# A change to a kernel

A Trainium2 kernel in raw Bass. Each change is traced through the code before it is run; then its result is given, and at the end why.

## The inputs

From the reference program:

~~~python
kernel_name = 'mk_seq_preln_d2_jaxref_r8_5db1d4'
~~~

The reference program's inputs, by name, type and shape:

~~~text
L0_attn_x: float32 [4, 512, 256]
L0_attn_Wq: float32 [256, 256]
L0_attn_bq: float32 [256]
L0_attn_Wkv: float32 [32, 256]
L0_attn_bkv: float32 [32]
L0_ffn_gate_w: float32 [2, 256]
L0_ffn_w_gate: float32 [2, 1024, 256]
L0_ffn_w_up: float32 [2, 1024, 256]
L0_ffn_w_down: float32 [2, 256, 1024]
L1_attn_W_xproj: float32 [48, 256]
L1_attn_W_dt: float32 [256, 32]
L1_attn_b_dt: float32 [256]
L1_attn_A_log: float32 [256, 8]
L1_attn_D_param: float32 [256]
L1_ffn_gate_w: float32 [64, 256]
L1_ffn_w_gate: float32 [64, 256, 176]
L1_ffn_w_up: float32 [64, 256, 176]
L1_ffn_w_down: float32 [64, 176, 256]
L1_ffn_sh_gate: float32 [352, 256]
L1_ffn_sh_up: float32 [352, 256]
L1_ffn_sh_down: float32 [256, 352]
~~~

## The kernel

This version passes the check below. Parts that the changes do not touch are left out, as marked.

~~~python
from contextlib import ExitStack
import concourse.bass as bass
from concourse import mybir
F32 = mybir.dt.float32
U32 = mybir.dt.uint32
I32 = mybir.dt.int32
ALU = mybir.AluOpType
ACT = mybir.ActivationFunctionType
AX = mybir.AxisListType.X
P = 128
B, L, D = 4, 512, 256
N = B * L
J = L // P
K = D // P
H, HD = 16, 16
QKV = D + 2 * HD
FF = 1024
HALF = FF // 512
S0 = J + 1
SLOTS = S0 * P
STEPS = S0 * HALF
NS = 8
R = D // 8
GROUP = 2
GROUPS = K * NS // GROUP
PER_CHUNK = GROUPS // K
# ... lines 27 to 45 left out
NEWTON = 3
LN = 3 * J + 3 + 3 * NEWTON
AT_DIFF, AT = 4, 9
RT_SEL, RT_DIFF, RT = J + 1, J + 2, J + 11
# ... lines 50 to 55 left out
ROUNDS = CAP // 8
RD = 2 * ROUNDS + 1
class Ring:
    def __init__(self, slots):
        self.slots, self.k, self.wide = slots, 0, False
    def next(self, uses=1):
        k = self.k
        self.free_at = k - (0 if self.wide else 1)
        self.wide = uses > 1
        self.k += uses
        return k % self.slots, k
    def so_far(self):
        return self.k
def wait_from_one(eng, sem, count):
    if not isinstance(count, int) or count > 0:
        eng.wait_ge(sem, count)
def wait_apart(eng, passed, *waits):
    for sem, value in waits:
        wait_from_one(eng, sem, value)
    if any(not isinstance(v, int) for _, v in waits):
        eng.sem_inc(passed, 1)
def build(nc, x, wq_t, bq, wkv_t, bkv, gate0, wg0_t, wu0_t, wd0_t, wx_t, wdt_t, b_dt, a_log, d_par,
          gate1_t, wgu1, wd1, shg_t, shu_t, shd_t, out):
    with ExitStack() as ctx:
        def sb(name, shape, dt=F32):
            return ctx.enter_context(nc.sbuf_tensor(name, shape, dt))
        def ps(name):
            return ctx.enter_context(nc.psum_tensor(name, [P, 512], F32))
        def sem(name):
            return ctx.enter_context(nc.semaphore(name))
        x_res = sb("x_res", [P, B * J, D])
        ident = sb("ident", [P, P])
        before_me = sb("before_me", [P, P])
        ones = sb("ones", [P, P])
        tok_local = sb("tok_local", [P, J])
        last_slot = sb("last_slot", [P, J])
        tok_value = sb("tok_value", [P, B * J])
        tile_thr = sb("tile_thr", [1, S0])
# ... lines 94 to 100 stand in the diff
        dn0 = big[:, 2 * K * 2 * FF:].rearrange("p (e c d) -> p e c d", e=2, c=8)
        front_sizes = dict(xn_f=J * D, front_t=K * S0 * P, xn_t=K * J * P, act_buf=4 * 512, mix=J * D, xs=S0 * D)
        front_area = sb("front_area", [P, sum(front_sizes.values())])
# ... lines 104 to 108 left out
        scan_sizes = dict(hs=HS_RING * GROUP * L, d_a=2 * GROUP * L, delta=K * L, sp_z=K * L, d_diag=K * P)
# ... lines 110 to 123 left out
        w_x = sb("w_x", [P, K, R + 2 * NS])
        w_dt = sb("w_dt", [R, D])
        bdt_col = sb("bdt_col", [P, K])
        a_col = sb("a_col", [P, K, NS])
# ... lines 128 to 140 left out
        xs_t = front_t.rearrange("p (k j t) -> p k j t", k=K, j=S0)
        act_buf = in_front["act_buf"]
        h0 = act_buf[:, 0:1024].rearrange("p (s f) -> p s f", s=2)
        h0_t = act_buf[:, 1024:2048].rearrange("p (s f) -> p s f", s=2)
# ... lines 145 to 154 stand in the diff
        qkv = xf[:, :, 0:QKV]
        back_t = sb("back_t", [P, K, J, P])
# ... lines 157 to 163 stand in the diff
        delta = in_scan["delta"].rearrange("p (c l) -> p c l", c=K)
        d_a = in_scan["d_a"].rearrange("p (i n l) -> p i n l", i=2, n=GROUP)
        hs = in_scan["hs"].rearrange("p (i n l) -> p i n l", i=HS_RING, n=GROUP)
# ... lines 167 to 176 left out
        work = sb("work", [CAP, CAP + L])
# ... lines 178 to 180 left out
        idx_get, idx_put = (att_s[:].rearrange("p r n -> p (r n)")[:, n:n + PAIRS].bitcast(U32)
# ... lines 182 to 200 left out
        turn_ps = [ps("turn_ps0"), ps("turn_ps1")]
        ssm_ps = ps("ssm_ps")
        misc_ps = ps("misc_ps")
# ... lines 204 to 210 stand in the diff
        part_rows = nc.dram_tensor("part_rows", (PART_ROWS, D), F32).ap()
        part_of = part_rows[0:PER_TOKEN * N, :].rearrange("(i p r) d -> i p (r d)", p=P, r=PER_TOKEN)[:, :, D:D + part_size]
        x_loaded = [sem(f"x_loaded{b}") for b in range(B)]
        w_attn_loaded = sem("w_attn_loaded")
        w_ffn_loaded = sem("w_ffn_loaded")
        w_ssm_loaded = sem("w_ssm_loaded")
        w_tail_loaded = sem("w_tail_loaded")
        pool_consts = sem("pool_consts")
# ... lines 219 to 224 stand in the diff
        misc_moved = sem("misc_moved")
        gap_ready = sem("gap_ready")
# ... lines 227 to 232 left out
        ln_steps = [sem(f"ln_steps{i}") for i in range(4)]
        attn_steps = sem("attn_steps")
        attn_exp = sem("attn_exp")
# ... lines 236 to 242 stand in the diff
        x_after_ffn = sem("x_after_ffn")
        bc_stored = sem("bc_stored")
# ... lines 245 to 262 left out
        table_stored = sem("table_stored")
# ... lines 264 to 279 left out
        part_loaded = [sem(f"part_loaded{i}") for i in range(TILES)]
        parts_summed = sem("parts_summed")
# ... lines 282 to 305 stand in the diff
        def in_stage(uses, name, s):
            if uses is MISCS and name == "ffn":
                return 1 if s >= 3 and s % HALF == 1 else 0
            return 0 if name == "ffn" and s == 0 else uses.get(name, 0)
# ... lines 310 to 328 stand in the diff
        block = ctx.enter_context(nc.Block())
        @block.sync
        def _(sp):
            _, misc, _, _ = rings()
            def row(v, n):
                return v.rearrange("(o n) -> o n", o=1).broadcast_to([P, n])
            xv = x.rearrange("(t p) d -> p t d", p=P)
# ... lines 336 to 343 stand in the diff
                for g, w in ((0, wg0_t), (1, wu0_t)):
                    sp.dma_start(gu0[:, e, :, g, :], w[e].rearrange("(k p) f -> p k f", p=P)
                                 ).then_inc(w_ffn_loaded, 16)
                sp.dma_start(dn0[:, e, :, :], wd0_t[e].rearrange("(c p) d -> p c d", p=P)).then_inc(w_ffn_loaded, 16)
            for b in range(1, B):
# ... lines 349 to 357 left out
            sp.dma_start(w_shd[:, 0:2, :], shd_t[0:256, :].rearrange("(c p) d -> p c d", p=P)).then_inc(w_tail_loaded, 16)
            sp.dma_start(w_shd[0:SH_ROWS[2], 2, :], shd_t[256:FSH, :]).then_inc(w_tail_loaded, 16)
# ... lines 360 to 366 stand in the diff
                sp.dma_start(ysorted_dram.rearrange("(s p) d -> p s d", p=P), xs).then_inc(ys_stored, 16)
            def ssm_proj(b, _):
                _, use = misc.next(1 + K)
                wait_apart(sp, passed["sp"], (misc_moved, use + 1))
                sp.dma_start(bc_dram, x_dbl[R:R + 2 * NS, :]).then_inc(bc_stored, 16)
                wait_apart(sp, passed["sp"], (bc_stored, (b + 1) * 16))
                wait_apart(sp, passed["sp"], (hc_ready, b * GROUPS))
                sp.dma_start(bc[:].rearrange("p n l -> p (n l)"),
                             bc_dram.rearrange("(o n) l -> o (n l)", o=1).broadcast_to([P, 2 * NS * L])
                             ).then_inc(bc_loaded, 16)
            def places(b, _):
                wait_apart(sp, passed["sp"], (scores_copied, b + 1))
                sp.dma_start(table[0:N, :].rearrange("(b j p) d -> p b j d", b=B, p=P)[:, b, :, :],
                             xf[:]).then_inc(table_stored, 16)
            def ssm_exp(b, _):
                for j in range(J):
                    sp.dma_start(part_of[b * J + j].rearrange("p (r d) -> p r d", r=TOPK),
                                 zeros[:, 0:D].unsqueeze(1).broadcast_to([P, TOPK, D])).then_inc(parts_clear, 16)
            def weights(p):
                if p < AHEAD_IN_BIG:
                    sp.wait_ge(y_copied, B * S0)
                elif p < AHEAD_EARLY:
                    sp.wait_ge(x_after_ffn, B * J)
                elif p < RING - 1:
                    sp.wait_ge(group_summed, B * GROUPS)
                elif p < RING:
                    sp.wait_ge(hc_ready, B * GROUPS)
# ... lines 394 to 397 left out
            def weights_ahead(b, _):
                for p in range(AHEAD_EARLY):
                    weights(p)
            def weights_more(b, _):
# ... lines 402 to 404 left out
            run(sp, dict(ffn_load=ffn_load, ffn_out=ffn_out, ssm_proj=ssm_proj, ssm_exp=ssm_exp, places=places,
                         weights_ahead=weights_ahead, weights_more=weights_more),
                [(misc, MISCS, ("ssm_proj",))])
# ... lines 408 to 415 left out
        def _(pool):
            nc.gpsimd.memset(zeros[:], 0.0).then_inc(pool_consts, 1)
            nc.gpsimd.memset(ones[:], 1.0).then_inc(pool_consts, 1)
# ... lines 419 to 422 left out
            nc.gpsimd.affine_select(out=before_me[:], in_=ones[:], compare_op=ALU.is_gt, fill=0.0, base=0,
                                    pattern=[[1, P]], channel_multiplier=-1).then_inc(pool_consts, 1)
            for dst, pattern, base, mult in ((tok_local[:], [[P, J]], 0, 1),
                                             (last_slot[:], [[-P, J]], SLOTS - 1, -1),
                                             (tok_value[:], [[-PER_TOKEN * L, B], [TOPK - PER_TOKEN * P, J]],
                                              PER_TOKEN * N, -PER_TOKEN),
                                             (tile_thr[:], [[-P, S0]], L, 0),
# ... lines 430 to 452 stand in the diff
            def fetch(p):
                pool.indirect_dma_start(xg[p % ROW_RING], None, table,
                                        bass.IndirectOffsetOnAxis(idx_get[:, p:p + 1], 0)
# ... lines 456 to 461 stand in the diff
                    fetch(p)
            run(pool, dict(route_slots=route_slots, ffn_out=ffn_out, gates=gates, tables=tables))
            for p in range(PAIRS):
                pool.wait_ge(yo_halves, 2 * (p + 1))
                pool.indirect_dma_start(part_rows, bass.IndirectOffsetOnAxis(idx_put[:, p:p + 1], 0),
# ... lines 467 to 470 left out
        def _(pe):
            turn, misc, gu, _ = rings()
            expert_of, gu_use, h_use = {}, {}, {}
            def transposes(blocks, *ready):
                slot, use = turn.next()
                wait_apart(pe, passed["pe"], (turn_moved, use - 1), *ready)
# ... lines 477 to 484 left out
            def attn_turn(b, _):
                if b == 0:
                    pe.wait_ge(pool_consts, 10)
                    pe.wait_ge(w_attn_loaded, 16 * 5)
                pe.wait_ge(ln_steps[0], (b + 1) * LN)
                turn_tiles(xn_f, J)
            def attn_qkv(b, j):
                _, use = misc.next()
# ... lines 493 to 499 stand in the diff
                _, use = misc.next()
                wait_from_one(pe, misc_moved, use)
                pe.matmul(misc_ps[:, 0:J], before_me[:], rt[:, 6, 0:J], start=True, stop=True)
                pe.matmul(misc_ps[:, J:2 * J], ones[:], rt[:, 6, 0:J], start=True, stop=True).then_inc(misc_filled, 1)
            def ffn_in(b, _):
                if b == 0:
# ... lines 506 to 512 stand in the diff
                j, half = s // HALF, s % HALF
                slot, use = gu.next()
                gu_use[s] = use
                wait_from_one(pe, gu_used, gu.free_at)
                for g, bank in ((0, gate_ps[slot]), (1, up_ps[slot])):
                    for k in range(K):
                        mm = pe.matmul(bank[:], xs_t[:, k, j, :],
                                       gu0[:, expert_of[j], k, g, half * 512:(half + 1) * 512],
# ... lines 521 to 526 left out
            def down(b, j):
                _, use = misc.next()
                pe.wait_ge(turn_moved, h_use[j * HALF + HALF - 1] + 1)
                wait_apart(pe, passed["pe"], (misc_moved, use))
                for half in range(HALF):
                    for c in range(4):
                        mm = pe.matmul(misc_ps[:, 0:D], h0_t[:, half, c * P:(c + 1) * P],
                                       dn0[:, expert_of[j], half * 4 + c, :],
                                       start=(half == 0 and c == 0), stop=(half == HALF - 1 and c == 3))
                mm.then_inc(misc_filled, 1)
            def ffn(b, s):
# ... lines 538 to 542 left out
            def ffn_tail(b, _):
                turn_h(b, STEPS - 1)
                down(b, S0 - 1)
            def ssm_in(b, _):
                pe.wait_ge(w_ssm_loaded, 16 * 5)
                pe.wait_ge(ln_steps[2], (b + 1) * LN)
                turn_tiles(xn_s, J)
            def ssm_proj(b, _):
                _, use = misc.next()
                pe.wait_ge(misc_moved, use)
                for k in range(K):
                    mm = pe.matmul(misc_ps[0:R + 2 * NS, :], w_x[:, k, :], y_fm[:, k, :],
                                   start=(k == 0), stop=(k == K - 1))
                mm.then_inc(misc_filled, 1)
                for c in range(K):
                    _, use = misc.next()
                    pe.wait_ge(misc_moved, use)
                    pe.matmul(misc_ps[:], w_dt[:, c * P:(c + 1) * P], x_dbl[0:R, :], start=True, stop=True
                              ).then_inc(misc_filled, 1)
            def sum_states(b, g):
                c = g // PER_CHUNK
                if b == 0 and g == 0:
                    pe.wait_ge(diag_ready, K)
                if g % PER_CHUNK == 0:
                    wait_from_one(pe, y_moved, b * K + c)
                    pe.matmul(ssm_ps[:], d_diag[:, c, :], y_fm[:, c, :], start=True, stop=False)
                pe.wait_ge(hc_ready, b * GROUPS + g + 1)
                for n in range(GROUP):
                    mm = pe.matmul(ssm_ps[:], ident[:], hs[:, g % HS_RING, n, :], start=False,
# ... lines 572 to 580 stand in the diff
                for j0 in range(0, J, 2):
                    transposes([((jj * K + c) * P, P, P, y_fm[:, c, (j0 + jj) * P:(j0 + jj + 1) * P])
                                for jj in range(2) for c in range(K)])
            def gates_in(b, _):
                pe.wait_ge(w_tail_loaded, 16 * 5)
                pe.wait_ge(ln_steps[3], (b + 1) * LN)
                turn_tiles(xf, J)
            def gates(b, _):
                _, use = misc.next()
                pe.wait_ge(misc_moved, use)
                for j in range(J):
                    for k in range(K):
                        mm = pe.matmul(misc_ps[:, j * E:(j + 1) * E], gate_t[:, k, j, :], w_g1[:, k, :],
                                       start=(k == 0), stop=(k == K - 1))
                mm.then_inc(misc_filled, 1)
            def places(b, _):
                transposes([(j * P, P, E, marked[:, j, 0:E]) for j in range(J)], (top_steps, (b + 1) * TOP))
            def shared_mm(b, m):
                rows = SH_ROWS[m]
                slot, use = gu.next(2 if m == 2 else 1)
# ... lines 601 to 610 left out
            def shared_out(b, h):
                pe.wait_ge(gu_used, shared_used[b])
                _, use = misc.next()
                pe.wait_ge(misc_moved, use)
# ... lines 615 to 620 left out
            def tables(b, _):
# ... lines 622 to 624 left out
            run(pe, dict(attn_turn=attn_turn, attn_qkv=attn_qkv, route_slots=route_slots, ffn_in=ffn_in, ffn=ffn,
                         ffn_tail=ffn_tail, ssm_in=ssm_in, ssm_proj=ssm_proj, ssm=ssm, ssm_skip=ssm_skip,
                         ssm_out=ssm_out, gates_in=gates_in, gates=gates, places=places, shared_mm=shared_mm, shared_out=shared_out, tables=tables))
# ... lines 628 to 680 left out
        def _(act):
            act.preload_act_table_set("exp_and_others")
            turn, misc, gu, _ = rings()
            def move_turned(out_ap, of_bank):
                slot, use = turn.next()
                act.wait_ge(turn_filled, use + 1)
                nc.scalar.copy(out_ap, of_bank(turn_ps[slot])).then_inc(turn_moved, 1)
# ... lines 688 to 692 left out
            def attn_turn(b, _):
                move_tiles(xn_attn_t, J)
            def attn_qkv(b, j):
                _, use = misc.next()
                act.wait_ge(misc_filled, use + 1)
                wait_from_one(act, attn_steps, b * AT)
                wait_from_one(act, table_stored, 16 * (b - 2))
                nc.scalar.copy(qkv[:, j, :], misc_ps[:, 0:QKV]).then_inc(misc_moved, 1)
                if j == J - 1:
                    act.wait_ge(misc_moved, use + 1)
                    act.sem_inc(qkv_copied, 1)
            def attn_score(b, _):
                act.wait_ge(attn_steps, b * AT + AT_DIFF)
                nc.scalar.activation(att_s[:, 3, :], att_s[:, 2, :], ACT.Exp, scale=HD ** -0.5).then_inc(attn_exp, 1)
            def route_gate(b, _):
                act.wait_ge(route_steps, b * RT + RT_DIFF)
                nc.scalar.activation(rt[:, 3, 0:J], rt[:, 2, 0:J], ACT.Exp).then_inc(route_exp, 1)
            def ffn_in(b, _):
                move_tiles(xs_t, S0)
            def half_tanh(rows, uses):
                slot, use = gu.next(uses)
                act.wait_ge(gu_filled, use + uses)
# ... lines 715 to 719 left out
            def move_y(b, j):
                _, use = misc.next()
                act.wait_ge(misc_filled, use + 1)
                nc.scalar.copy(xs[:, j, :], misc_ps[:, 0:D]).then_inc(misc_moved, 1)
                act.wait_ge(misc_moved, use + 1)
                act.sem_inc(y_copied, 1)
            def ffn(b, s):
# ... lines 727 to 731 left out
            def ffn_tail(b, _):
                move_h(STEPS - 1)
                move_y(b, S0 - 1)
            def ssm_in(b, _):
# ... lines 736 to 738 left out
                move_tiles(back_t, J)
            def ssm_proj(b, _):
# ... lines 741 to 747 stand in the diff
                    act.wait_ge(misc_filled, use + 1)
                    nc.scalar.activation(sp_z[:, c, :], misc_ps[:], ACT.Identity, bias=bdt_col[:, c:c + 1]
                                         ).then_inc(misc_moved, 1)
                act.wait_ge(misc_moved, use + 1)
                act.sem_inc(z_copied, 1)
            def ssm_exp(b, _):
# ... lines 754 to 761 left out
            def ssm_delta(b, _):
# ... lines 763 to 767 left out
            def ssm(b, g):
                c, n0 = g // (NS // GROUP), g % (NS // GROUP) * GROUP
                if g == 0:
# ... lines 771 to 777 stand in the diff
                    nc.scalar.activation(d_a[:, g % 2, n, 1:L], delta[:, c, 1:L], ACT.Exp,
                                         scale=a_col[:, c, n0 + n:n0 + n + 1]).then_inc(da_ready, 1)
            def move_sum(b, c):
                act.wait_ge(group_summed, b * GROUPS + (c + 1) * PER_CHUNK)
                nc.scalar.copy(y_fm[:, c, :], ssm_ps[:]).then_inc(y_moved, 1)
            def ssm_skip(b, _):
                move_sum(b, K - 1)
            def gates_in(b, _):
                move_tiles(gate_t, J)
            def gates(b, _):
                _, use = misc.next()
                act.wait_ge(misc_moved, use + 1)
                nc.scalar.activation(sc[:], sc[:], ACT.Exp).then_inc(gate_exp, 1)
            def places(b, _):
                wait_from_one(act, round_steps, b * RD)
                act.wait_ge(dve_consts, 4)
                move_turned(work[:, CAP:CAP + L], lambda bank: bank[0:E, :])
            def shared_mm(b, m):
                half_tanh(SH_ROWS[m], 2 if m == 2 else 1)
            def tables(b, _):
                move_turned(ids_t, lambda bank: bank[:, 0:E])
            run(act, dict(attn_turn=attn_turn, attn_qkv=attn_qkv, attn_score=attn_score, route_gate=route_gate, ffn_in=ffn_in, ffn=ffn,
                          ffn_tail=ffn_tail, ssm_in=ssm_in, ssm_proj=ssm_proj, ssm_exp=ssm_exp, ssm_delta=ssm_delta, ssm=ssm,
                          ssm_skip=ssm_skip, gates_in=gates_in, gates=gates, places=places, shared_mm=shared_mm,
                          tables=tables),
                [(misc, MISCS, ("attn_qkv", "ssm_proj", "gates", "ffn", "ffn_tail")), (turn, TURNS, ("attn_turn", "ffn_in", "ffn", "ffn_tail", "ssm_in", "gates_in", "places", "tables"))])
            def move_rows(p):
                act.wait_ge(xg_turned, p + 1)
                nc.scalar.copy(xg_t[:, p % 2, :, :], turn_ps[0][:, 0:K * P].rearrange("p (k t) -> p k t", k=K)
# ... lines 807 to 827 left out
        def _(dve):
            turn, misc, gu, silu_ring = rings()
            tt, ts, stt = nc.vector.tensor_tensor, nc.vector.tensor_scalar, nc.vector.scalar_tensor_tensor
            reduce, recip = nc.vector.tensor_reduce, nc.vector.reciprocal
            def wide(ap, n):
                return ap.unsqueeze(2).broadcast_to([P, ap.shape[1], n])
            def norm(n, b, dst):
# ... lines 835 to 837 left out
                wait_apart(dve, passed["dve"], (s, b * LN + J))
                for j in range(J):
                    nc.vector.bn_aggr(mv[:, j, :], ln_st[n][:, j, :]).then_inc(s, 1)
                dve.wait_ge(s, b * LN + 2 * J)
                ts(w[:, 0, :], mv[:, :, 1], EPS, None, ALU.add).then_inc(s, 1)
                dve.wait_ge(s, b * LN + 2 * J + 1)
                v, t, r = (w[:, row, :] for row in range(3))
                ts(t.bitcast(I32), v.bitcast(I32), 1, None, ALU.logical_shift_right).then_inc(s, 1)
                dve.wait_ge(s, b * LN + 2 * J + 2)
                ts(r.bitcast(I32), t.bitcast(I32), -1.0, float(HALF_EXPONENT), ALU.mult, ALU.add).then_inc(s, 1)
                for step in range(NEWTON):
                    dve.wait_ge(s, b * LN + 2 * J + 3 + 3 * step)
                    tt(t, r, r, ALU.mult).then_inc(s, 1)
                    dve.wait_ge(s, b * LN + 2 * J + 4 + 3 * step)
                    stt(out=t, in0=t, scalar=-0.5, in1=v, op0=ALU.mult, op1=ALU.mult).then_inc(s, 1)
                    dve.wait_ge(s, b * LN + 2 * J + 5 + 3 * step)
                    stt(out=r, in0=t, scalar=1.5, in1=r, op0=ALU.add, op1=ALU.mult).then_inc(s, 1)
                dve.wait_ge(s, b * LN + 2 * J + 3 + 3 * NEWTON)
# ... lines 856 to 858 left out
            def attn_in(b, _):
# ... lines 860 to 869 left out
            def attn_score(b, _):
# ... lines 871 to 873 left out
                tt(w4, q4, k4, ALU.mult).then_inc(attn_steps, 1)
                dve.wait_ge(attn_steps, b * AT + 1)
                reduce(score, mix.rearrange("p j (h d) -> p (j h) d", h=H), AX, ALU.add).then_inc(attn_steps, 1)
                dve.wait_ge(attn_steps, b * AT + 2)
                reduce(best, score.unsqueeze(2), AX, ALU.max).then_inc(attn_steps, 1)
                dve.wait_ge(attn_steps, b * AT + 3)
                tt(diff, score, best, ALU.subtract).then_inc(attn_steps, 1)
            def attn_add(b, _):
                v4 = qkv[:, :, D + HD:QKV].unsqueeze(2).broadcast_to([P, J, H, HD])
                dve.wait_ge(attn_exp, b + 1)
                reduce(den, ex.unsqueeze(2), AX, ALU.add).then_inc(attn_steps, 1)
                dve.wait_ge(attn_steps, b * AT + 5)
                recip(rec, den).then_inc(attn_steps, 1)
                dve.wait_ge(attn_steps, b * AT + 6)
                tt(prob, ex, rec, ALU.mult).then_inc(attn_steps, 1)
                dve.wait_ge(attn_steps, b * AT + 7)
                tt(w4, v4, prob.rearrange("p (j h) -> p j h", j=J).unsqueeze(3).broadcast_to([P, J, H, HD]),
                   ALU.mult).then_inc(attn_steps, 1)
                dve.wait_ge(attn_steps, b * AT + 8)
                xb = x_res[:, bass.ds(b * J, J), :]
                tt(xb, xb, mix, ALU.add).then_inc(attn_steps, 1)
                wait_apart(dve, passed["dve"], (attn_steps, (b + 1) * AT))
            def route_gate(b, _):
                norm(1, b, xn_f)
                dve.wait_ge(ln_steps[1], (b + 1) * LN)
                s = route_steps
                if b == 0:
                    dve.wait_ge(w_attn_loaded, 16 * 5)
                    tt(g0_row[:, 1, :], g0_row[:, 1, :], g0_row[:, 0, :], ALU.subtract).then_inc(gap_ready, 1)
                    dve.wait_ge(gap_ready, 1)
                gap = rt[:, 0, 0:J]
                for j in range(J):
                    nc.vector.tensor_tensor_reduce(out=mix[:, j, :], in0=xn_f[:, j, :], in1=g0_row[:, 1, :],
                                                   scale=1.0, scalar=0.0, op0=ALU.mult, op1=ALU.add,
                                                   accum_out=rt[:, 0, j:j + 1]).then_inc(s, 1)
                dve.wait_ge(s, b * RT + J)
                ts(rt[:, 6, 0:J], gap, 0.0, None, ALU.is_gt).then_inc(s, 1)
                stt(out=rt[:, 2, 0:J], in0=gap, scalar=-1.0, in1=gap, op0=ALU.mult, op1=ALU.min).then_inc(s, 1)
            def route_slots(b, _):
                s = route_steps
# ... lines 914 to 920 stand in the diff
                dve.wait_ge(misc_moved, use + 1)
                nc.vector.tensor_tensor_scan(rt[:, 8, 0:J], ones[:, 0:J], rt[:, 7, J:2 * J], 0.0,
                                             ALU.mult, ALU.add).then_inc(s, 1)
                tt(rt[:, 9, 0:J], rt[:, 7, 0:J], rt[:, 7, J:2 * J], ALU.subtract).then_inc(s, 1)
                tt(rt[:, 10, 0:J], rt[:, 6, 0:J], last_slot[:], ALU.mult).then_inc(s, 1)
                dve.wait_ge(s, b * RT + J + 7)
                tt(rt[:, 11, 0:J], rt[:, 9, 0:J], rt[:, 8, 0:J], ALU.add).then_inc(s, 1)
# ... lines 928 to 935 stand in the diff
                dve.wait_ge(tanh_ready, n + 1)
                s = sig[0:rows, slot, :]
                stt(out=s, in0=s, scalar=1.0, in1=gate_ps[slot][0:rows, :], op0=ALU.add, op1=ALU.mult
                    ).then_inc(silu_steps, 1)
                dve.wait_ge(silu_steps, n + 1)
                w = 512 // uses
# ... lines 942 to 960 stand in the diff
                wait_from_one(dve, group_summed, b * GROUPS)
                norm(2, b, xn_s)
            def ssm_proj(b, _):
                if b == 0:
                    dve.wait_ge(a_ready, 1)
                    for c in range(K):
                        ts(d_diag[:, c, :], ident[:], d_col[:, c:c + 1], None, ALU.mult).then_inc(diag_ready, 1)
                    ts(a_col[:], a_col[:], -1.0, None, ALU.mult).then_inc(a_ready, 1)
            def ssm_delta(b, _):
                s, done = z_steps, b * ZS
                dve.wait_ge(sp_funcs, b * SF + 3)
                stt(out=delta, in0=soft_t, scalar=1.0, in1=delta, op0=ALU.add, op1=ALU.mult).then_inc(s, 1)
                dve.wait_ge(sp_funcs, b * SF + 4)
                stt(out=soft_t, in0=soft_t, scalar=3.0, in1=sp_e, op0=ALU.add, op1=ALU.mult).then_inc(s, 1)
                for i, square in enumerate((soft_s0, soft_s1)):
                    dve.wait_ge(sp_funcs, b * SF + 5 + i)
                    dve.wait_ge(s, done + 2 + i)
                    stt(out=soft_t, in0=square, scalar=SOFT_ADD[i], in1=soft_t, op0=ALU.add, op1=ALU.mult
                        ).then_inc(s, 1)
                dve.wait_ge(s, done + 4)
                stt(out=delta, in0=sp_z, scalar=0.0, in1=soft_t, op0=ALU.max, op1=ALU.add).then_inc(s, 1)
            def ssm(b, g):
                c, n0 = g // PER_CHUNK, g % PER_CHUNK * GROUP
                flat = "p n l -> p (n l)"
                buf, at = hs[:, g % HS_RING, :, :], b * GROUPS + g
                if g == 0:
                    dve.wait_ge(bc_loaded, (b + 1) * 16)
                if n0 == 0:
                    dve.wait_ge(z_steps, (b + 1) * ZS)
                    tt(sp_z[:, c, :], delta[:, c, :], y_fm[:, c, :], ALU.mult).then_inc(du_ready, 1)
# ... lines 991 to 996 left out
                nc.vector.tensor_tensor_scan(buf.rearrange(flat), d_a[:, g % 2, :, :].rearrange(flat),
                                             buf.rearrange(flat), 0.0, ALU.mult, ALU.add).then_inc(scanned, 1)
                dve.wait_ge(scanned, at + 1)
                tt(buf, buf, bc[:, NS + n0:NS + n0 + GROUP, :], ALU.mult).then_inc(hc_ready, 1)
            def ssm_out(b, _):
                for j0 in range(0, J, 2):
# ... lines 1003 to 1005 left out
                    tt(xb, xb, turn_ps[slot][:].rearrange("p (j d) -> p j d", j=2), ALU.add).then_inc(x_after_ssm, 1)
                wait_apart(dve, passed["dve"], (x_after_ssm, (b + 1) * (J // 2)))
                dve.sem_inc(turn_moved, J // 2)
            def gates_in(b, _):
                wait_apart(dve, passed["dve"], (table_stored, b * 16))
                norm(3, b, xf)
            def gates(b, _):
# ... lines 1013 to 1018 left out
                tt(sc[:], lg, wide(sc_s[:, 0, :], E), ALU.subtract).then_inc(misc_moved, 1)
                dve.wait_ge(gate_exp, b + 1)
                reduce(sc_s[:, 1, :], sc[:], AX, ALU.add).then_inc(s, 1)
                dve.wait_ge(s, b * GT + 2)
                recip(sc_s[:, 2, :], sc_s[:, 1, :]).then_inc(s, 1)
                dve.wait_ge(s, b * GT + 3)
                wait_from_one(dve, scores_copied, b)
                tt(sc66[:, :, 0:E], sc[:], wide(sc_s[:, 2, :], E), ALU.mult).then_inc(s, 1)
                wait_apart(dve, passed["dve"], (s, (b + 1) * GT))
            def places(b, _):
# ... lines 1029 to 1036 left out
                wait_apart(dve, passed["dve"], (s, b * TOP + J + 2))
# ... lines 1038 to 1041 left out
                ts(chosen[:], marked[:, :, 0:E], -3.0, None, ALU.is_equal).then_inc(s, 1)
# ... lines 1043 to 1047 left out
                stt(out=nth[:], in0=nth[:], scalar=-1.0, in1=wide(tok_value[:, bass.ds(b * J, J)], E),
                    op0=ALU.mult, op1=ALU.add).then_inc(s, 1)
                dve.wait_ge(s, b * TOP + 2 * J + 5)
                tt(marked[:, :, 0:E], nth[:], chosen[:], ALU.mult).then_inc(s, 1)
            values_turned = {}
            def rounds(b, m):
# ... lines 1054 to 1056 left out
                first, last = m * ROUNDS // 3, (m + 1) * ROUNDS // 3
# ... lines 1058 to 1066 left out
            def shared(b, m):
                silu(SH_ROWS[m], hsh_t[0:SH_ROWS[m], m, :], 2 if m == 2 else 1)
            def shared_out(b, h):
                _, use = misc.next()
                dve.wait_ge(misc_filled, use + 1)
                xb = x_res[:, bass.ds(b * J + 2 * h, 2), :]
                tt(xb, xb, misc_ps[:].rearrange("p (j d) -> p j d", j=2), ALU.add).then_inc(misc_moved, 1)
# ... lines 1074 to 1079 left out
            def tables(b, _):
                stt(out=ids_z, in0=keep[:], scalar=0.0, in1=slot_no[:], op0=ALU.is_equal, op1=ALU.mult
                    ).then_inc(ids_steps, 1)
                dve.wait_ge(ids_steps, 1)
                for half in range(2):
                    stt(out=ids[:, half, :], in0=ids_z, scalar=float(PER_TOKEN * N), in1=keep[:], op0=ALU.add, op1=ALU.subtract
                        ).then_inc(ids_steps, 1)
                turn.next()
                dve.wait_ge(turn_moved, turn.so_far())
                by_pair = ids_t.rearrange("p (n e) -> p n e", e=2)
                for e in range(2):
                    rows = slice(e * CAP, (e + 1) * CAP)
                    nc.vector.tensor_copy(idx_put[rows, :], by_pair[rows, :, e]).then_inc(ids_steps, 1)
# ... lines 1093 to 1099 stand in the diff
                [(turn, TURNS, ("ssm_out", "tables")),
                 (misc, MISCS, ("route_slots", "gates", "shared_out"))])
            def weigh(p):
# ... lines 1103 to 1105 left out
                for e in range(2):
                    rows = slice(e * CAP, (e + 1) * CAP)
                    col = D + e + 2 * p
                    ts(yo[rows, at_yo, :], y_ps[par][rows, 0:D], xg[slot][rows, col:col + 1], None,
                       ALU.mult).then_inc(yo_halves, 1)
            def pair(p):
# ... lines 1112 to 1114 left out
                stt(out=s, in0=s, scalar=1.0, in1=gate_ps[par][:, 0:F1], op0=ALU.add, op1=ALU.mult
                    ).then_inc(silu1_steps, 1)
                dve.wait_ge(silu1_steps, p + 1)
                stt(out=h1[:, par, :], in0=s, scalar=0.5, in1=gate_ps[par][:, F1:FSH], op0=ALU.mult, op1=ALU.mult
# ... lines 1119 to 1125 left out
            for i in range(0, TILES, 2):
                part, xt = parts[i + 1], x_res[:, i + 1, :]
                dve.wait_ge(part_loaded[i + 1], 16)
                tt(part[:, 0:half], part[:, 0:half], part[:, half:2 * half], ALU.add).then_inc(part_steps, 1)
                dve.wait_ge(part_steps, 3 * (i // 2) + 1)
                tt(part[:, 0:D], part[:, 0:D], part[:, D:2 * D], ALU.add).then_inc(part_steps, 1)
                tt(xt, xt, part[:, 2 * D:3 * D], ALU.add).then_inc(part_steps, 1)
                dve.wait_ge(part_steps, 3 * (i // 2) + 3)
                tt(xt, xt, part[:, 0:D], ALU.add).then_inc(out_ready, 1)
                dve.wait_ge(parts_summed, i // 2 + 1)
                tt(x_res[:, i, :], x_res[:, i, :], sum_ps[i], ALU.add).then_inc(out_ready, 1)
# ... lines 1137 to 1167 left out
~~~

## The check

Each version is built for the chip and then run in the instruction-level simulator with its race detector on. The run must end, and the outputs must be finite and agree with the reference within bounds. A version can fail by a data race, a semaphore race, a deadlock, NaN or inf, wrong values, a read of memory that it has not written, or a refusal by the build. The simulator fills memory that was never written with NaN and refuses most reads of bytes that still belong to an earlier tile. The race detector takes semaphore waits and drains, with what follows from them, as order. Queue order serves between TensorE's matmuls and transposes, except in the row-tile case below; on another engine it does not order a compute instruction's write after an earlier compute instruction's read, whatever the distance. It also counts as data races, when nothing orders them, two engines on one PSUM bank and 32-partition quadrant, reads included; two matmuls from different row tiles of one tiling mode into one bank and quadrant; and two Pool instructions in which different Q7 cores both read or both write the same 16 partitions, the cores being counted from each operand's start partition. A wait on an engine's compute instruction covers its earlier compute instructions. Most reads of SBUF or PSUM bytes last written under another tensor's name are refused, padding included.

## Change 1, to the kernel above

~~~diff
--- before.py
+++ after.py
@@ -94,7 +94,6 @@
         slot_no = sb("slot_no", [E, CAP])
         zeros = sb("zeros", [P, XW])
         w_qkv = sb("w_qkv", [P, K, QKV])
-        b_qkv = sb("b_qkv", [P, QKV])
         g0_row = sb("g0_row", [P, 2, D])
         big = sb("big", [P, 2 * K * 2 * FF + 2 * 8 * D])
         gu0 = big[:, 0:2 * K * 2 * FF].rearrange("p (e k g f) -> p e k g f", e=2, k=K, g=2)
@@ -145,10 +144,9 @@
         att_s = sb("att_s", [P, 7, J * H])
         mix = in_front["mix"].rearrange("p (j d) -> p j d", j=J)
         rt = sb("rt", [P, 13, 2 * J])
-        rt_ex = sb("rt_ex", [1, S0], I32)
-        slot_new = sb("slot_new", [P, J], U32)
-        slot_idx = sb("slot_idx", [P, J], U32)
-        slot_w = sb("slot_w", [P, J])
+        rt_ex = sb("rt_ex", [1, B, S0], I32)
+        slot_idx = sb("slot_idx", [P, B, J], U32)
+        slot_w = sb("slot_w", [P, B, J])
         xs = in_front["xs"].rearrange("p (s d) -> p s d", s=S0)
         sig = sb("sig", [P, 2, 512])
         xf = sb("xf", [P, J, XW])
@@ -157,7 +155,9 @@
         y_fm = back_t[:].rearrange("p k j t -> p k (j t)")
         gate_t = sb("gate_t", [P, K, J, P])
         gate_fm = gate_t[:].rearrange("p k j t -> p k (j t)")
-        x_dbl = sb("x_dbl", [R + 2 * NS, L])
+        x_dbl_area = sb("x_dbl", [P, L])
+        x_dbl = x_dbl_area[0:R + 2 * NS, :]
+        b_qkv = x_dbl_area[64:65, 0:QKV]
         bc = sb("bc", [P, 2 * NS, L])
         sp_z = in_scan["sp_z"].rearrange("p (c l) -> p c l", c=K)
         hsh_t = sb("hsh_t", [P, 3, L])
@@ -204,7 +204,7 @@
         y_ps = [ssm_ps, misc_ps]
         banks = (*gate_ps, *up_ps, *turn_ps, ssm_ps, misc_ps)
         sum_ps = {i: banks[i // 2][:, 0:D] for i in range(0, TILES, 2)}
-        sorted_dram = nc.dram_tensor("sorted_dram", (SLOTS, D), F32).ap()
+        sorted_dram = [nc.dram_tensor(f"sorted_dram{b}", (SLOTS, D), F32).ap() for b in range(B)]
         ysorted_dram = nc.dram_tensor("ysorted_dram", (SLOTS, D), F32).ap()
         bc_dram = nc.dram_tensor("bc_dram", (2 * NS, L), F32).ap()
         table = nc.dram_tensor("table", (TABLE_ROWS, XW), F32).ap()
@@ -219,6 +219,7 @@
         dve_consts = sem("dve_consts")
         a_ready = sem("a_ready")
         scratch_clear = sem("scratch_clear")
+        sorted_clear = [sem(f"sorted_clear{b}") for b in range(B)]
         turn_filled = sem("turn_filled")
         turn_moved = sem("turn_moved")
         misc_filled = sem("misc_filled")
@@ -236,7 +237,6 @@
         route_steps = sem("route_steps")
         route_exp = sem("route_exp")
         rows_sorted = sem("rows_sorted")
-        slot_kept = sem("slot_kept")
         sorted_loaded = sem("sorted_loaded")
         ys_stored = sem("ys_stored")
         yt_loaded = sem("yt_loaded")
@@ -282,24 +282,35 @@
         part_steps = sem("part_steps")
         out_ready = sem("out_ready")
         passed = {e: sem(f"passed_{e}") for e in ("sp", "pool", "pe", "dve")}
-        order = [("F", "ffn_in"), ("B", "ssm_in"), ("B", "ssm_proj"), ("G", "gates_in"), ("B", "ssm_exp"),
-                 ("F", "ffn", 0), ("A", "attn_in"), ("G", "gates"), ("B", "ssm_delta"), ("F", "ffn", 1),
-                 ("A", "attn_turn"), ("G", "places"), ("B", "ssm", 0), ("A", "attn_qkv", 0), ("F", "ffn", 2),
-                 ("A", "attn_qkv", 1), ("G", "rounds", 0), ("B", "ssm", 1), ("F", "ffn", 3),
-                 ("A", "attn_qkv", 2), ("G", "rounds", 1), ("F", "ffn", 4), ("A", "attn_qkv", 3), ("B", "ssm", 2),
-                 ("F", "ffn", 5), ("A", "attn_score"), ("G", "rounds", 2), ("F", "ffn", 6), ("B", "ssm", 3),
-                 ("A", "attn_add"), ("F", "ffn", 7), ("A", "route_gate"), ("F", "ffn", 8), ("B", "ssm", 4),
-                 ("F", "ffn", 9), ("A", "route_slots"), ("G", "shared_mm", 0), ("F", "ffn_tail"),
-                 ("G", "shared", 0), ("B", "ssm", 5), ("G", "shared_mm", 1), ("G", "shared", 1), ("B", "ssm", 6),
-                 ("G", "shared_mm", 2), ("G", "shared", 2), ("W", "weights_ahead"), ("B", "ssm", 7),
-                 ("F", "ffn_out"), ("A", "ffn_load"), ("G", "shared_out", 0), ("B", "ssm_skip"), ("W", "weights_more"), ("B", "ssm_out"),
-                 ("N", "ssm_norm"), ("G", "shared_out", 1),
-                 ("L", "gates_in"), ("L", "gates"), ("L", "places"), ("L", "rounds", 0), ("L", "rounds", 1),
-                 ("L", "rounds", 2), ("L", "shared_mm", 0), ("L", "shared_mm", 1), ("L", "tables"),
-                 ("L", "shared", 0), ("L", "shared", 1), ("L", "shared_mm", 2), ("L", "shared", 2),
-                 ("L", "shared_out", 0), ("L", "shared_out", 1)]
+        def attention(b):
+            return [("attn_in", b), ("attn_turn", b), ("attn_qkv", b, 0), ("attn_qkv", b, 1), ("attn_qkv", b, 2),
+                    ("attn_qkv", b, 3), ("attn_score", b), ("attn_add", b), ("route_gate", b), ("route_slots", b)]
+        first = [*attention(0), ("ffn_load", 0), ("ffn_in", 0)]
+        others = [*attention(1), *attention(2), *attention(3)]
+        for i in range(STEPS):
+            first += [("ffn", 0, i), *others[3 * i:3 * i + 3]]
+        first += [("ffn_tail", 0), ("ffn_out", 0), ("ffn_load", 1), ("ssm_norm", 0)]
+        streams = [("F", "ffn_in"), ("F", "ffn", 0), ("B", "ssm_in"), ("B", "ssm_proj"), ("G", "gates_in"),
+                   ("B", "ssm_exp"), ("F", "ffn", 1), ("G", "gates"), ("B", "ssm_delta"), ("F", "ffn", 2),
+                   ("G", "places"), ("B", "ssm", 0), ("F", "ffn", 3), ("B", "ssm", 1), ("F", "ffn", 4),
+                   ("G", "rounds", 0), ("B", "ssm", 2), ("F", "ffn", 5), ("B", "ssm", 3), ("F", "ffn", 6),
+                   ("G", "rounds", 1), ("B", "ssm", 4), ("F", "ffn", 7), ("F", "ffn", 8), ("B", "ssm", 5),
+                   ("F", "ffn", 9), ("G", "rounds", 2), ("F", "ffn_tail"), ("B", "ssm", 6), ("W", "weights_ahead"),
+                   ("G", "shared_mm", 0), ("G", "shared", 0), ("B", "ssm", 7), ("G", "shared_mm", 1),
+                   ("G", "shared", 1), ("F", "ffn_out"), ("G", "shared_mm", 2), ("F", "ffn_load"), ("F", "ssm_norm"),
+                   ("G", "shared", 2), ("B", "ssm_skip"), ("W", "weights_more"), ("B", "ssm_out"),
+                   ("G", "shared_out", 0), ("G", "shared_out", 1)]
+        last = [("gates_in",), ("gates",), ("places",), ("rounds", 0), ("rounds", 1), ("rounds", 2), ("shared_mm", 0),
+                ("shared_mm", 1), ("tables",), ("shared", 0), ("shared", 1), ("shared_mm", 2), ("shared", 2),
+                ("shared_out", 0), ("shared_out", 1)]
+        def turn_of(b):
+            batch = {"F": b + 1, "B": b, "G": b - 1, "W": b}
+            there = {"F": b + 1 < B, "B": True, "G": b > 0, "W": b == B - 1}
+            return [(name, batch[side] + (name == "ffn_load"), *part) for side, name, *part in streams
+                    if there[side] and not (name == "ffn_load" and b + 2 == B)]
+        order = [*first, *(stage for b in range(B) for stage in turn_of(b)),
+                 *((name, B - 1, *part) for name, *part in last)]
         order = [(*stage, 0)[0:3] for stage in order]
-        AHEAD = {"A": 2, "F": 1, "B": 0, "W": 0, "G": -1, "L": -1, "N": 1}
         TURNS = dict(attn_turn=2, ffn_in=3, ffn=1, ffn_tail=1, ssm_in=2, ssm_out=2, gates_in=2, places=1,
                      tables=1)
         MISCS = dict(attn_qkv=1, route_slots=1, ssm_proj=1 + K, gates=1, shared_out=1, ffn=1, ffn_tail=1)
@@ -310,19 +321,12 @@
         def rings():
             return Ring(2), Ring(1), Ring(2), Ring(1)
         def run(eng, stages, skips=()):
-            def turn_of(batch, sides):
-                for side, name, s in order:
-                    if side not in sides:
-                        continue
-                    for ring, uses, mine in skips:
-                        if name not in mine and in_stage(uses, name, s):
-                            ring.next(uses[name])
-                    if name in stages:
-                        stages[name](batch + AHEAD[side], s)
-            batches = {"A": range(B), "F": range(B), "B": range(B), "W": [B - 1], "G": range(B - 1), "L": [B - 1],
-                       "N": range(B)}
-            for turn_no in range(-2, B + 1):
-                turn_of(turn_no, [side for side in AHEAD if turn_no + AHEAD[side] in batches[side]])
+            for name, batch, s in order:
+                for ring, uses, mine in skips:
+                    if name not in mine and in_stage(uses, name, s):
+                        ring.next(uses[name])
+                if name in stages:
+                    stages[name](batch, s)
         def run_pairs(part):
             for p in range(PAIRS):
                 part(p)
@@ -336,8 +340,8 @@
             sp.dma_start(x_res[:, 0:J, :], xv[:, 0:J, :]).then_inc(x_loaded[0], 16)
             sp.dma_start(w_qkv[:, :, 0:D], wq_t.rearrange("(k p) n -> p k n", p=P)).then_inc(w_attn_loaded, 16)
             sp.dma_start(w_qkv[:, :, D:QKV], wkv_t.rearrange("(k p) n -> p k n", p=P)).then_inc(w_attn_loaded, 16)
-            sp.dma_start(b_qkv[:, 0:D], row(bq, D)).then_inc(w_attn_loaded, 16)
-            sp.dma_start(b_qkv[:, D:QKV], row(bkv, 2 * HD)).then_inc(w_attn_loaded, 16)
+            sp.dma_start(b_qkv[:, 0:D], bq.rearrange("(o n) -> o n", o=1)).then_inc(w_attn_loaded, 16)
+            sp.dma_start(b_qkv[:, D:QKV], bkv.rearrange("(o n) -> o n", o=1)).then_inc(w_attn_loaded, 16)
             sp.dma_start(g0_row[:].rearrange("p e d -> p (e d)"),
                          row(gate0.rearrange("e d -> (e d)"), 2 * D)).then_inc(w_attn_loaded, 16)
             for e in range(2):
@@ -360,7 +364,7 @@
             def ffn_load(b, _):
                 wait_apart(sp, passed["sp"], (rows_sorted, (b + 1) * 16 * J))
                 wait_apart(sp, passed["sp"], (x_after_ffn, b * J))
-                sp.dma_start(xs, sorted_dram.rearrange("(s p) d -> p s d", p=P)).then_inc(sorted_loaded, 16)
+                sp.dma_start(xs, sorted_dram[b].rearrange("(s p) d -> p s d", p=P)).then_inc(sorted_loaded, 16)
             def ffn_out(b, _):
                 wait_apart(sp, passed["sp"], (y_copied, (b + 1) * S0))
                 wait_apart(sp, passed["sp"], (yt_loaded, b * 16 * J))
@@ -430,23 +434,23 @@
                                              (slot_no[:], [[1, CAP]], 0, CAP)):
                 nc.gpsimd.iota(dst, pattern, base=base, channel_multiplier=mult,
                                allow_small_or_imprecise_dtypes=True).then_inc(pool_consts, 1)
-            pool.dma_start(sorted_dram.rearrange("(s p) d -> p s d", p=P),
-                           zeros[:, 0:D].unsqueeze(1).broadcast_to([P, S0, D])).then_inc(scratch_clear, 16)
+            for b in range(B):
+                pool.dma_start(sorted_dram[b].rearrange("(s p) d -> p s d", p=P),
+                               zeros[:, 0:D].unsqueeze(1).broadcast_to([P, S0, D])).then_inc(sorted_clear[b], 16)
             empty_rows = table[N:TABLE_ROWS, :].rearrange("(a p) d -> p a d", p=P)
             pool.dma_start(empty_rows, zeros[:].unsqueeze(1).broadcast_to(empty_rows.shape)
                            ).then_inc(scratch_clear, 16)
-            pool.wait_ge(scratch_clear, 32)
             def route_slots(b, _):
-                wait_apart(pool, passed["pool"], (ln_steps[1], (b + 1) * LN), (route_steps, (b + 1) * RT),
-                           (sorted_loaded, b * 16))
+                wait_apart(pool, passed["pool"], (ln_steps[1], (b + 1) * LN), (route_steps, (b + 1) * RT))
+                pool.wait_ge(sorted_clear[b], 16)
                 for j in range(J):
-                    pool.indirect_dma_start(sorted_dram, bass.IndirectOffsetOnAxis(slot_new[:, j:j + 1], 0),
+                    pool.indirect_dma_start(sorted_dram[b], bass.IndirectOffsetOnAxis(slot_idx[:, b, j:j + 1], 0),
                                             xn_f[:, j, :], None).then_inc(rows_sorted, 16)
             def ffn_out(b, _):
-                wait_apart(pool, passed["pool"], (slot_kept, (b + 1) * 2), (ys_stored, (b + 1) * 16))
+                wait_apart(pool, passed["pool"], (ys_stored, (b + 1) * 16))
                 for j in range(J):
                     pool.indirect_dma_start(xs[:, j, :], None, ysorted_dram,
-                                            bass.IndirectOffsetOnAxis(slot_idx[:, j:j + 1], 0)).then_inc(yt_loaded, 16)
+                                            bass.IndirectOffsetOnAxis(slot_idx[:, b, j:j + 1], 0)).then_inc(yt_loaded, 16)
             def gates(b, _):
                 wait_apart(pool, passed["pool"], (gate_steps, (b + 1) * GT))
                 nc.gpsimd.tensor_copy(xf[:, :, D:XW], sc66[:, :, 0:E]).then_inc(scores_copied, 1)
@@ -456,6 +460,7 @@
                                         ).then_inc(xg_loaded[p % ROW_RING], 16)
             def tables(b, _):
                 pool.wait_ge(ids_steps, 6)
+                pool.wait_ge(scratch_clear, 16)
                 pool.wait_ge(table_stored, 16 * B)
                 pool.wait_ge(parts_clear, 16 * TILES)
                 for p in range(ROW_RING):
@@ -493,7 +498,7 @@
                 wait_from_one(pe, misc_moved, use)
                 for k in range(K):
                     pe.matmul(misc_ps[:, 0:QKV], xn_attn_t[:, k, j, :], w_qkv[:, k, :], start=(k == 0), stop=False)
-                pe.matmul(misc_ps[:, 0:QKV], ones[0:1, :], b_qkv[0:1, :], start=False, stop=True
+                pe.matmul(misc_ps[:, 0:QKV], ones[64:65, :], b_qkv, start=False, stop=True
                           ).then_inc(misc_filled, 1)
             def route_slots(b, _):
                 pe.wait_ge(route_steps, b * RT + RT_SEL)
@@ -506,7 +511,7 @@
                     pe.wait_ge(w_ffn_loaded, 16 * 6)
                 wait_apart(pe, passed["pe"], (route_steps, (b + 1) * RT))
                 for j in range(S0):
-                    expert_of[j] = pe.value_load(rt_ex[0:1, j:j + 1], min_val=0, max_val=1)
+                    expert_of[j] = pe.value_load(rt_ex[0:1, b, j:j + 1], min_val=0, max_val=1)
                 pe.wait_ge(sorted_loaded, (b + 1) * 16)
                 turn_tiles(xs, S0)
             def gate_up(b, s):
@@ -572,9 +577,10 @@
                                    stop=(g % PER_CHUNK == PER_CHUNK - 1 and n == GROUP - 1))
                 mm.then_inc(group_summed, 1)
             def ssm(b, g):
-                if g >= 1:
-                    sum_states(b, g - 1)
+                if g >= 2:
+                    sum_states(b, g - 2)
             def ssm_skip(b, _):
+                sum_states(b, GROUPS - 2)
                 sum_states(b, GROUPS - 1)
             def ssm_out(b, _):
                 pe.wait_ge(y_moved, (b + 1) * K)
@@ -741,7 +747,7 @@
                 _, use = misc.next()
                 act.wait_ge(misc_filled, use + 1)
                 wait_from_one(act, bc_stored, b * 16)
-                nc.scalar.copy(x_dbl[:], misc_ps[0:R + 2 * NS, :]).then_inc(misc_moved, 1)
+                nc.scalar.copy(x_dbl, misc_ps[0:R + 2 * NS, :]).then_inc(misc_moved, 1)
                 wait_from_one(act, dbu_ready, b * GROUPS)
                 for c in range(K):
                     _, use = misc.next()
@@ -771,7 +777,7 @@
                     act.wait_ge(z_steps, (b + 1) * ZS)
                     act.wait_ge(a_ready, 2)
                     act.wait_ge(dve_consts, 1)
-                if g == PER_CHUNK + 1:
+                if g == PER_CHUNK + 2:
                     move_sum(b, 0)
                 wait_from_one(act, scanned, b * GROUPS + max(g - 1, 0))
                 for n in range(GROUP):
@@ -914,7 +920,7 @@
                 dve.wait_ge(route_exp, b + 1)
                 ts(rt[:, 4, 0:J], rt[:, 3, 0:J], 1.0, None, ALU.add).then_inc(s, 1)
                 dve.wait_ge(s, b * RT + J + 3)
-                recip(rt[:, 5, J:2 * J], rt[:, 4, 0:J]).then_inc(s, 1)
+                recip(slot_w[:, b, :], rt[:, 4, 0:J]).then_inc(s, 1)
                 _, use = misc.next()
                 dve.wait_ge(misc_filled, use + 1)
                 nc.vector.tensor_copy(rt[:, 7, :], misc_ps[:, 0:2 * J]).then_inc(misc_moved, 1)
@@ -928,8 +934,8 @@
                 dve.wait_ge(s, b * RT + J + 8)
                 tt(rt[:, 12, 0:J], tok_local[:], rt[:, 11, 0:J], ALU.subtract).then_inc(s, 1)
                 dve.wait_ge(s, b * RT + J + 9)
-                tt(slot_new[:], rt[:, 12, 0:J], rt[:, 10, 0:J], ALU.add).then_inc(s, 1)
-                ts(rt_ex[:], tile_thr[:], rt[0:1, 8, J - 1:J], None, ALU.is_le).then_inc(s, 1)
+                tt(slot_idx[:, b, :], rt[:, 12, 0:J], rt[:, 10, 0:J], ALU.add).then_inc(s, 1)
+                ts(rt_ex[:, b, :], tile_thr[:], rt[0:1, 8, J - 1:J], None, ALU.is_le).then_inc(s, 1)
             def silu(rows, dst, uses):
                 slot, use = gu.next(uses)
                 _, n = silu_ring.next()
@@ -942,19 +948,13 @@
                 for u in range(0, 512, w):
                     stt(out=dst[:, u:u + w], in0=s[:, u:u + w], scalar=0.5, in1=up_ps[slot][0:rows, u:u + w],
                         op0=ALU.mult, op1=ALU.mult).then_inc(gu_used, 1)
-            def ffn_in(b, _):
-                wait_from_one(dve, yt_loaded, b * 16 * J)
-                dve.wait_ge(route_steps, (b + 1) * RT)
-                nc.vector.tensor_copy(slot_idx[:], slot_new[:]).then_inc(slot_kept, 1)
-                nc.vector.tensor_copy(slot_w[:], rt[:, 5, J:2 * J]).then_inc(slot_kept, 1)
             def ffn(b, s):
                 silu(P, h0[:, s % 2, :], 1)
             def ffn_out(b, _):
                 dve.wait_ge(yt_loaded, (b + 1) * 16 * J)
-                dve.wait_ge(slot_kept, (b + 1) * 2)
                 for j in range(J):
                     xt = x_res[:, b * J + j, :]
-                    stt(out=xt, in0=xs[:, j, :], scalar=slot_w[:, j:j + 1], in1=xt,
+                    stt(out=xt, in0=xs[:, j, :], scalar=slot_w[:, b, j:j + 1], in1=xt,
                         op0=ALU.mult, op1=ALU.add).then_inc(x_after_ffn, 1)
                 wait_apart(dve, passed["dve"], (x_after_ffn, (b + 1) * J))
             def ssm_norm(b, _):
@@ -1093,7 +1093,7 @@
                 dve.wait_ge(ids_steps, 5)
                 ts(idx_get, idx_put, 3, None, ALU.logical_shift_right).then_inc(ids_steps, 1)
             run(dve, dict(attn_in=attn_in, attn_score=attn_score, attn_add=attn_add,
-                          route_gate=route_gate, route_slots=route_slots, ffn_in=ffn_in, ffn=ffn, ffn_out=ffn_out,
+                          route_gate=route_gate, route_slots=route_slots, ffn=ffn, ffn_out=ffn_out,
                           ssm_norm=ssm_norm, ssm_proj=ssm_proj, ssm_delta=ssm_delta, ssm=ssm,
                           ssm_out=ssm_out, gates_in=gates_in, gates=gates, places=places, shared=shared,
                           shared_out=shared_out, rounds=rounds, tables=tables),
~~~

### Trace

1. The hunks in order.
 - `b_qkv` stops being a tensor and becomes `x_dbl_area[64:65, 0:QKV]`, with `x_dbl` widened to P partitions and the old name kept for rows 0:48.
 - `rt_ex`, `slot_idx` and `slot_w` gain a batch index. `slot_new` goes.
 - `sorted_dram` becomes one DRAM tensor per batch, each with its own `sorted_clear[b]`. `slot_kept` goes.
 - `order` is now a flat list: attention of batch 0, then FFN of batch 0 interleaved with attention of batches 1, 2 and 3, then one turn per batch, then a tail. `AHEAD` and the turn loop in `run` go.
 - sync: bias loads write one row; `ffn_load` reads `sorted_dram[b]`.
 - Pool: the clears are split, `scratch_clear` is awaited at 16 in `tables`, and the `sorted_loaded` wait in `route_slots` goes.
 - PE: the bias matmul reads partition 64, `value_load` reads row b, and `sum_states` lags by two groups.
 - ACT: `x_dbl[:]` becomes `x_dbl`, and `move_sum` shifts to `PER_CHUNK + 2`.
 - DVE: reciprocal, slots and experts are written per batch, and the `ffn_in` stage is removed.

2. Does the bias row collide with `x_dbl`? R = 256/8 = 32 and NS = 8, so `x_dbl` covers partitions 0 to 47. The bias is at partition 64, columns 0 to 287 of 512. The DMAs write it under the tensor name `x_dbl`, and PE waits `w_attn_loaded, 16 * 5`; the number of DMAs stays five. Nothing else printed writes partition 64, so the bytes stay the bias.

3. Is `ones[64:65, :]` with `b_qkv` a legal matmul? Both operands start at 64, one of the row starts 0/32/64/96 which the Trainium skill's TensorE page names. The row tile changes from 0 to 64. Another 32-row matmul into `misc_ps` is `w_dt` against `x_dbl[0:R, :]` at row tile 0. Each side first waits on `misc_moved` at its use, and ACT raises that after waiting on `misc_filled`. The two writes are therefore ordered by semaphores and not only by the queue.

4. Are the per-batch slots safe? `recip(slot_w[:, b, :], ...)` still increments `route_steps`, and the slot and expert writes keep their two increments, so RT = J + 11 = 15 still counts. Pool and PE wait at `(b + 1) * RT`. In `ffn_out`, DVE waits `yt_loaded`, which follows from gathers that follow the scatter, which waited on `route_steps`. The reciprocal of that batch is thereby covered. No later batch rewrites those columns, so the removed copies carry no needed wait.

5. Are the cleared DRAM buffers ready before the scatter? `pool.wait_ge(sorted_clear[b], 16)` stands before the four indirect DMAs of batch b, and the buffer of batch b is written by no other batch. `sorted_loaded` protected reuse of one buffer, which no longer occurs. `scratch_clear` now has one printed DMA adding 16, and `tables` waits for 16. This one closes.

6. The order, by hand. L = 512 and P = 128 give J = 4, S0 = 5, HALF = 2, STEPS = 10. `others` has 30 stages, ten per batch. Trip i = 0 gives `ffn 0 0`, then `attn_in 1`, `attn_turn 1`, `attn_qkv 1 0`. Trip i = 6 adds others[18:21]: `route_gate 2`, `route_slots 2`, `attn_in 3`. Trip i = 7 adds others[21:24]: `attn_turn 3`, `attn_qkv 3 0`, `attn_qkv 3 1`. Trip i = 9 ends with `route_slots 3`. Then come `ffn_tail`, `ffn_out`, `ffn_load 1` and `ssm_norm 0`. Only after that does turn_of(0) start.

7. Which waits carry a batch distance from the old schedule? Before, attention ran at turn + 2 and G at turn − 1, three batches apart. `qkv = xf[:, :, 0:QKV]` lies on `xf`, which the gates also use, and ACT's unchanged `attn_qkv` holds `wait_from_one(act, table_stored, 16 * (b - 2))`. For b = 0 the value is −32, for b = 1 −16, for b = 2 it is 0: no wait. For b = 3 it is 16. The suspicion: can `table_stored` reach 16 when ACT arrives at `attn_qkv 3 0`?

8. The printed writer of `table_stored` is the sync stage `places(b)`, with `.then_inc(table_stored, 16)`. The other printed users agree with four increments: `gates_in` on DVE waits `b * 16`, and Pool's `tables` waits `16 * B`. So 16 means that `places 0` has stored. In the new list `places` is a G stage, `there["G"]` is `b > 0`, and its batch is b − 1. `places 0` therefore lies in turn_of(1), after all of `first` and all of turn_of(0).

9. Can sync reach `places 0` while ACT is held? sync waits there on `scores_copied`, 1. Pool raises that in `gates 0` after `gate_steps` reaches GT. DVE produces those steps after the gate matmul and after `gate_exp`, which is an ACT instruction in `gates 0`. It also needs `gate_t`, moved by ACT in `gates_in 0`. Both ACT stages stand after `attn_qkv 3 0` in the one `order` that `run` walks for every engine. ACT's stream is in order, so it never issues them.

10. Might another path release it? sync stalls sooner still. Its `ffn_out 0` needs `y_copied` at S0 = 5, which ACT raises in `move_y`, and the tail tile is moved only in `ffn_tail 0`, after the held stage. PE fills `misc_ps` for `attn_qkv 3 0` and then waits on `misc_moved` from ACT. DVE waits for the QKV copies of batch 3. No printed line outside `places` increments `table_stored`. The cycle is ACT → sync `places 0` → Pool `gates 0` → DVE and ACT `gates 0` → ACT itself.

11. Is anything earlier at fault? Up to trip 7, the `xn_attn_t` overwrite at `attn_turn(b + 1)` follows ACT's own wait on `misc_filled` for the previous batch's last QKV matmul. `h0`, `mix`, `xs`, `xs_t` and `xn_t` are distinct parts of `front_area` in `front_sizes`. The waits inside `attn_in` are left out, so their ordering of `xn_f` against the scatter cannot be read. The two-group lag of `sum_states` matters only in `ssm`, after the stall: at g = 6 ACT moves chunk 0 after PE's fourth group from g = 5, so the move itself is served. HS_RING is left out.

12. Weighing. The hold at `attn_qkv 3 0` does not depend on timing: the value 16 is required on every schedule and its only printed source comes later than the waiter on the waiter's own queue. No race or refusal is established before it. The forecast is that the run stops with the engines waiting on each other.

Verdict before the run: it deadlocks (chance of passing: 3 in 100).

### Result

The version deadlocked.

~~~text
DeadlockException: Deadlock detected!
simulate(): machine quiescent with 30 timeline(s) still parked — deadlock:
  core 0 I-1256: parked on SemWait { wait: SyncWait { sync_type: semaphore, id: 119, ant_name: Some("misc_moved"), wait_mode: sem_ge_imm, wait_value: Some(19), wait_reg: None }, receive_overhead_ns: 29 }
  core 0 I-327: parked on SemWait { wait: SyncWait { sync_type: semaphore, id: 128, ant_name: Some("ln_steps1"), wait_mode: sem_ge_imm, wait_value: Some(96), wait_reg: None }, receive_overhead_ns: 8 }
  core 0 I-4924: parked on SemWait { wait: SyncWait { sync_type: semaphore, id: 159, ant_name: Some("table_stored"), wait_mode: sem_ge_imm, wait_value: Some(16), wait_reg: None }, receive_overhead_ns: 8 }
  core 0 I-6198: parked on SemWait { wait: SyncWait { sync_type: semaphore, id: 124, ant_name: Some("tanh_ready"), wait_mode: sem_ge_imm, wait_value: Some(9), wait_reg: None }, receive_overhead_ns: 7 }
[cut]
~~~

## Trying a fix

Step 7 found it: ACT is parked on `table_stored` 16, while PE's `misc_moved` 19, DVE's `tanh_ready` 9 and Pool's `ln_steps1` 96 follow. All attention now precedes every use of `xf` by the gates, so the old wait should go; `attn_steps` already guards `qkv` reuse.

~~~diff
--- before.py
+++ after.py
@@ -703,5 +703,4 @@
                 act.wait_ge(misc_filled, use + 1)
                 wait_from_one(act, attn_steps, b * AT)
-                wait_from_one(act, table_stored, 16 * (b - 2))
                 nc.scalar.copy(qkv[:, j, :], misc_ps[:, 0:QKV]).then_inc(misc_moved, 1)
                 if j == J - 1:
~~~

Without the line ACT can copy batch 3. No table store precedes it, and `gates_in 0` writes `xf` only after DVE's wait for `attn_steps` 36. Later stages now run for the first time: the early `ssm_norm` is served, since PE can reach `ssm_skip`. The likely remaining risk is a left-out wait between `xn_f` and the scatters, or one tied to the old order; a pass is still more probable. Chance of passing: 77 in 100.

The patched version passed the check.

The run confirms that with the ACT wait gone the kernel ends, without a race and with outputs in bounds; it was not run on a chip. The patch cures the fault, adds no order and keeps every part of the change. No other printed wait needs the same repair. The forecast's fear about `xn_f` rested on left-out lines; no race showed there, though no run tested that order alone.

## Why change 1 failed

An engine issues its stages in the order of the list, so a wait is met only if its increment needs nothing that stands behind the wait on the same engine. The rule comes from the code. In the passing kernel, turn 1 ran `places 0` before `attn_qkv 3 0`, and the wait kept the QKV copy off `xf` while the table store read it. A chip would hang too (not run): the Trainium skill's page on hangs lists unsatisfiable semaphore waits as a cause.

The trace in hindsight. Steps 7 to 9 decided it, and they hold. Step 10 has one false detail: "DVE waits for the QKV copies of batch 3". DVE is parked in the silu of `ffn 0 8`, which comes after `attn_qkv 3 1` and before `attn_score 3`. Step 12 puts the source "on the waiter's own queue"; the increment is on sync's queue, and what stands later on ACT's queue is the work that it depends on, as step 9 has it. Step 3 weighed the bias matmul against `w_dt` only, not against the full-height matmuls just before it in the same bank. The patched version keeps that row, the per-batch buffers and the lag in `sum_states`, so for the simulator those doubts are settled. The left-out waits of `attn_in` and the value of HS_RING, which step 11 could not read, served in the passing run as well.

To carry over. When stages are reordered in a list that every engine walks, recheck each unchanged wait, those that carry a batch offset first, and see that its increment does not depend on work that comes later on the waiter's own queue.
